# A change to a kernel

A Trainium2 kernel in Tile for eight cores. Each change is traced through the code before it is run; then its result is given, and at the end why.

## The reference

~~~python
import numpy as np
import jax
import jax.numpy as jnp
def _softmax(x, axis=-1):
    return jax.nn.softmax(x, axis=axis)
def _gelu(x):
    return jax.nn.gelu(x, approximate=True)
def _silu(x):
    return jax.nn.silu(x)
def _sigmoid(x):
    return jax.nn.sigmoid(x)
def _layernorm(x, axis=-1, eps=1e-05):
    m = jnp.mean(x, axis=axis, keepdims=True)
    v = jnp.var(x, axis=axis, keepdims=True)
    return (x - m) / jnp.sqrt(v + eps)
def _scatter_add(tgt, idx, src, axis=0):
    return tgt.at[idx].add(src)
def _segment_sum(src, seg, n):
    return jax.ops.segment_sum(src, seg, n)
kernel_name = 'mk_adj_resnorm_d2_adj_r2_eb3365'
def setup_float32(seed: int=0):
    np.random.seed(seed)
    _w = jnp.asarray
    def _rec_inputs():
        import jax
        import jax.numpy as jnp
        _gk = jax.random.key(0)
        x = 1.071e-05 + 0.05001 * jax.random.normal(jax.random.fold_in(_gk, 1), (3072, 128), jnp.float32)
        _a = jax.random.bernoulli(jax.random.fold_in(_gk, 2), 0.00520833, (3072, 3072))
        _a = jnp.logical_or(_a, jnp.eye(3072, dtype=bool))
        _af = _a.astype(jnp.float32)
        _af = _af * jax.random.uniform(jax.random.fold_in(_gk, 3), (3072, 3072), jnp.float32, 0.05, 0.00016276)
        adj = _af
        return (x, adj)
    x, adj = _rec_inputs()
    def _L0_gnn_setup():
        import jax, jax.numpy as jnp
        import numpy as np
        N = 3072
        H = 128
        HEADS = 2
        BLOCKS = 2
        TOPK = 3
        key = jax.random.key(0)
        ks = jax.random.split(key, 10)
        s = 0.05
        hidden = jax.random.normal(ks[0], (N, H), jnp.float32) * s
        A_Global = jax.random.uniform(ks[1], (N, N), jnp.float32) * (1.0 / N)
        w_h = jax.random.normal(ks[2], (3 * H, H), jnp.float32) * s
        w_hf = jax.random.normal(ks[3], (2 * H, H), jnp.float32) * s
        wq = jax.random.normal(ks[4], (BLOCKS, H, H), jnp.float32) * s
        wk = jax.random.normal(ks[5], (BLOCKS, H, H), jnp.float32) * s
        wv = jax.random.normal(ks[6], (BLOCKS, H, H), jnp.float32) * s
        ffn_w = jax.random.normal(ks[7], (BLOCKS, H, H), jnp.float32) * s
        ffn_b = jax.random.normal(ks[8], (BLOCKS, H), jnp.float32) * s
        return {'hidden': hidden, 'A_Global': A_Global, 'w_h': w_h, 'w_hf': w_hf, 'wq': wq, 'wk': wk, 'wv': wv, 'ffn_w': ffn_w, 'ffn_b': ffn_b}
    _L0_gnn_all = _L0_gnn_setup()
    _L0_gnn_in = {k: v for k, v in _L0_gnn_all.items() if k in ('w_h', 'w_hf', 'wq', 'wk', 'wv', 'ffn_w', 'ffn_b')}
    del _L0_gnn_all
    def _L1_gnn_setup():
        import jax, jax.numpy as jnp
        import numpy as np
        N, D_IN, D_HID, D_OUT, K = (5000, 128, 128, 128, 3)
        def cheb_conv(x, L, W, b):
            Tx0 = x
            out = Tx0 @ W[0]
            Tx1 = L @ x
            out = out + Tx1 @ W[1]
            for k in range(2, W.shape[0]):
                Tx2 = 2.0 * (L @ Tx1) - Tx0
                out = out + Tx2 @ W[k]
                Tx0, Tx1 = (Tx1, Tx2)
            return out + b
        key = jax.random.key(0)
        ks = jax.random.split(key, 4)
        x = jax.random.normal(ks[0], (N, D_IN), dtype=jnp.float32)
        L = jax.random.normal(ks[1], (N, N), dtype=jnp.float32) / jnp.sqrt(jnp.float32(N))
        W0 = jax.random.normal(ks[2], (K, D_IN, D_HID), dtype=jnp.float32) / jnp.sqrt(jnp.float32(D_IN))
        b0 = jnp.zeros((D_HID,), dtype=jnp.float32)
        W1 = jax.random.normal(ks[3], (K, D_HID, D_OUT), dtype=jnp.float32) / jnp.sqrt(jnp.float32(D_HID))
        b1 = jnp.zeros((D_OUT,), dtype=jnp.float32)
        return {'x': x, 'L': L, 'W0': W0, 'b0': b0, 'W1': W1, 'b1': b1}
    _L1_gnn_all = _L1_gnn_setup()
    _L1_gnn_in = {k: v for k, v in _L1_gnn_all.items() if k in ('W0', 'b0', 'W1', 'b1')}
    del _L1_gnn_all
    return {'x': x, 'adj': adj, 'L0_gnn_w_h': _L0_gnn_in['w_h'], 'L0_gnn_w_hf': _L0_gnn_in['w_hf'], 'L0_gnn_wq': _L0_gnn_in['wq'], 'L0_gnn_wk': _L0_gnn_in['wk'], 'L0_gnn_wv': _L0_gnn_in['wv'], 'L0_gnn_ffn_w': _L0_gnn_in['ffn_w'], 'L0_gnn_ffn_b': _L0_gnn_in['ffn_b'], 'L1_gnn_W0': _L1_gnn_in['W0'], 'L1_gnn_b0': _L1_gnn_in['b0'], 'L1_gnn_W1': _L1_gnn_in['W1'], 'L1_gnn_b1': _L1_gnn_in['b1']}
def reference_float32(x, adj, L0_gnn_w_h, L0_gnn_w_hf, L0_gnn_wq, L0_gnn_wk, L0_gnn_wv, L0_gnn_ffn_w, L0_gnn_ffn_b, L1_gnn_W0, L1_gnn_b0, L1_gnn_W1, L1_gnn_b1):
    import jax
    import jax.numpy as jnp
    def _L0_gnn_ref(hidden, A_Global, w_h, w_hf, wq, wk, wv, ffn_w, ffn_b):
        import jax, jax.numpy as jnp
        import numpy as np
        N = 3072
        H = 128
        HEADS = 2
        BLOCKS = 2
        TOPK = 3
        dh = H // HEADS
        corr = hidden @ hidden.T
        corr = corr / jnp.linalg.norm(corr, axis=1, keepdims=True)
        A = A_Global + corr
        hw = hidden @ w_h.T
        h0, h1, h2 = jnp.split(hw, 3, axis=-1)
        f = A @ h0 @ w_hf.T
        f0, f1 = jnp.split(f, 2, axis=-1)
        x = h2 + jax.nn.relu(f0 + h1) * f1
        def split_heads(z):
            return z.reshape(N, HEADS, dh).transpose(1, 0, 2)
        for b in range(BLOCKS):
            q = split_heads(x @ wq[b].T)
            k = split_heads(x @ wk[b].T)
            v = split_heads(x @ wv[b].T)
            score = jnp.tanh(jnp.einsum('hnd,hmd->hnm', q, k))
            att = jnp.einsum('hnm,hmd->hnd', score, v)
            att = att.transpose(1, 0, 2).reshape(N, H)
            x = x + jax.nn.relu(att @ ffn_w[b].T + ffn_b[b])
        fenzi = x @ x.T
        fl = jnp.sqrt(jnp.sum(x * x + 1e-06, axis=1, keepdims=True))
        cos_sim = jax.nn.softmax(fenzi / (fl @ fl.T), axis=-1)
        top_v, top_i = jax.lax.top_k(cos_sim, TOPK)
        cw = jax.nn.softmax(top_v, axis=-1)
        neighbor_sess = jnp.sum(cw[..., None] * x[top_i], axis=1)
        return neighbor_sess
    def _L1_gnn_ref(x, L, W0, b0, W1, b1):
        import jax, jax.numpy as jnp
        import numpy as np
        N, D_IN, D_HID, D_OUT, K = (5000, 128, 128, 128, 3)
        def cheb_conv(x, L, W, b):
            Tx0 = x
            out = Tx0 @ W[0]
            Tx1 = L @ x
            out = out + Tx1 @ W[1]
            for k in range(2, W.shape[0]):
                Tx2 = 2.0 * (L @ Tx1) - Tx0
                out = out + Tx2 @ W[k]
                Tx0, Tx1 = (Tx1, Tx2)
            return out + b
        h = jax.nn.elu(cheb_conv(x, L, W0, b0))
        h = jax.nn.elu(cheb_conv(h, L, W1, b1))
        return h
    x = _layernorm(x + _L0_gnn_ref(x, adj, L0_gnn_w_h, L0_gnn_w_hf, L0_gnn_wq, L0_gnn_wk, L0_gnn_wv, L0_gnn_ffn_w, L0_gnn_ffn_b), axis=-1)
    x = _layernorm(x + _L1_gnn_ref(x, adj, L1_gnn_W0, L1_gnn_b0, L1_gnn_W1, L1_gnn_b1), axis=-1)
    return x
_drawn_inputs = setup_float32
def setup_float32(seed=0):
    import zlib
    import numpy as np
    out = dict(_drawn_inputs(seed))
    spreads = {'L1_gnn_b0': (0.0, 0.1), 'L1_gnn_b1': (0.0, 0.1)}
    factors = {}
    for name, (base, spread) in spreads.items():
        noise = np.random.default_rng([zlib.crc32(name.encode()), seed]).standard_normal(out[name].shape)
        drawn = base * np.exp(spread * noise) if base else spread * noise
        out[name] = jnp.asarray(drawn.astype(out[name].dtype))
    for name, factor in factors.items():
        out[name] = (out[name] * factor).astype(out[name].dtype)
    return out
def setup_inputs():
    return {k: jnp.asarray(v).astype(jnp.bfloat16) for k, v in setup_float32(0).items()}
def reference(**inputs):
    out = reference_float32(**{k: v.astype(jnp.float32) for k, v in inputs.items()})
    return jax.tree.map(lambda v: v.astype(jnp.bfloat16), out)
~~~

## The kernel

This version passes the check below. Parts that the changes do not touch are left out, as marked.

~~~python
import concourse.bass as bass
from concourse import mybir
from concourse.masks import make_identity
BF = mybir.dt.bfloat16
F32 = mybir.dt.float32
ACT = mybir.ActivationFunctionType
ALU = mybir.AluOpType
R, T, P = 8, 3, 128
GROUPS = [list(range(8))]
ORDER = [(0, 0), (0, 1), (1, 0), (1, 1), (0, 2), (1, 2), (2, 0), (2, 1), (2, 2)]
ORDERED = {mybir.EngineType.PE, mybir.EngineType.Activation, mybir.EngineType.DVE, mybir.EngineType.Pool}
def input_shard_spec():
    return {"adj": (("core_a", "core_b", "hbm"), None)}
def kernel(tc, ins, outs):
    nc = tc.nc
    out = outs[0]
    with (
        tc.sbuf_pool(name="const", bufs=1) as cp,
        tc.sbuf_pool(name="work", bufs=2) as wp,
        tc.psum_pool(name="psum", bufs=2) as pp,
        tc.tile_pool(name="dram", bufs=1, space=bass.MemoryType.DRAM) as dp,
    ):
        Body(tc, nc, ins, out, cp, wp, pp, dp).run()
class Body:
    def __init__(self, tc, nc, ins, out, cp, wp, pp, dp):
        self.tc, self.nc, self.ins, self.out = tc, nc, ins, out
        self.cp, self.wp, self.pp, self.dp = cp, wp, pp, dp
    def c(self, shape, dt, name):
        return self.cp.tile(shape, dt, name=name, tag=name)
    def w(self, shape, dt, name, bufs=2):
        return self.wp.tile(shape, dt, name=name, tag=name, bufs=bufs)
    def bank(self, k, shape, dt, name):
        self.nps = getattr(self, "nps", 0) + 1
        return self.pp.tile(shape, dt, name=f"{name}_{self.nps}", tag=f"ps{self.nps}", bufs=1, offset=2048 * k)
    def big(self, shape, dt, name):
        self.kb = (getattr(self, "kb", -1) + 1) % len(self.slots)
        return self.bank(2 * self.slots[self.kb], shape, dt, name)
    def rot(self, shape, dt, name):
        self.kr = (getattr(self, "kr", -1) + 1) % len(self.rots)
        return self.bank(self.rots[self.kr], shape, dt, name)
    def att_ps(self, shape, dt, name):
        return self.bank(6, shape, dt, name)
    def misc(self, shape, dt, name="misc"):
        self.kmm = (getattr(self, "kmm", -1) + 1) % len(self.miscs)
        return self.bank(self.miscs[self.kmm], shape, dt, name)
    def m1(self, shape, dt, name):
        if self.late:
            self.km = 13 - getattr(self, "km", 6)
            return self.bank(self.km, shape, dt, name)
        return self.misc(shape, dt, name)
    def warm(self, n, rhs, lhs=None):
        ps = self.att_ps([P, 512], F32, "warm")
        for _ in range(n):
            self.nc.tensor.matmul(ps[:, :rhs.shape[-1]], rhs[:, :P] if lhs is None else lhs, rhs, start=True, stop=True)
    def load(self):
        nc, ins = self.nc, self.ins
# ... lines 57 to 71 left out
        sy.dma_start(out=self.A[1][:], in_=adj[:, 1, :])
        for n in ("wk", "wv", "wq", "ffn_w"):
            self.nat[n] = self.c([P, 2, P], BF, "nat_" + n)
            if n == "ffn_w":
# ... lines 76 to 86 left out
    def consts(self):
# ... lines 88 to 92 left out
        self.wz = self.c([P, P], BF, "wz")
        nc.vector.memset(self.wz[:], 0.5)
        self.mhalf = self.c([P, 1], F32, "mhalf")
        nc.vector.memset(self.mhalf[:], -0.5)
        self.mone = self.c([P, 1], F32, "mone")
        nc.vector.memset(self.mone[:], -1.0)
        self.xe = self.c([P, P + 1], F32, "xe")
        nc.vector.memset(self.xe[:, P:], (1e-6 * P) ** 0.5)
        self.ones = self.c([2, P], BF, "ones")
        nc.vector.memset(self.ones[:], 1.0)
        iot = self.c([P, 24], mybir.dt.int32, "iot")
        nc.gpsimd.iota(iot[:], pattern=[[1, 24]], base=0, channel_multiplier=0)
        self.iota = self.c([P, 24], F32, "iota")
# ... lines 106 to 114 left out
        self.xl = self.c([P, T * P], BF, "xl")
        nc.scalar.copy(
            self.xl[:], self.xall[:].rearrange("p r t f -> p r (t f)")[:, bass.ds(pid, 1), :].rearrange("p o f -> p (o f)")
        )
    def setup(self):
        nc = self.nc
        V, S, PE = nc.vector, nc.scalar, nc.tensor
        G = self.att_ps([P, 512], F32, "G")
        for i in range(24):
            s = self.xall[:, i // 3, i % 3, :]
            PE.matmul(G[:, :P], s, s, start=(i == 0), stop=(i == 23))
        Gf = self.c([P, P], F32, "Gf")
        V.tensor_copy(Gf[:], G[:, :P])
        ps = self.rot([P, 3, P], BF, "xlps")
        for c in range(T):
            PE.transpose(ps[:, c, :], self.xl[:, c * P:(c + 1) * P], self.idb[:])
        xlT = self.c([P, 3, P], BF, "xlT")
        xlTf = self.c([P, 3, P], F32, "xlTf")
        S.copy(xlTf[:], ps[:])
        self.adj_quarter(0, 0)
        self.adj_quarter(0, 1)
        gx = self.rot([P, T * P], F32, "Gx")
        for c in range(T):
            PE.matmul(gx[:, c * P:(c + 1) * P], xlTf[:, c, :], Gf[:], start=True, stop=True)
        cn2 = self.c([P, T], F32, "cn2")
        rcn = self.c([P, T], F32, "rcn")
        for c in range(T):
            junk = self.w([P, P], F32, "junk")
            V.tensor_tensor_reduce(junk[:], gx[:, c * P:(c + 1) * P], self.xl[:, c * P:(c + 1) * P], 1.0, 0.0, ALU.mult, ALU.add, cn2[:, c:c + 1])
        nc.gpsimd.tensor_tensor(rcn[:], cn2[:], self.mhalf[:].to_broadcast([P, T]), ALU.pow)
        S.copy(xlT[:], ps[:])
        self.adj_quarter(0, 2)
        self.adj_quarter(0, 3)
        wps = self.rot([P, 4, P], BF, "wtps")
        for i, src in enumerate((self.whf[:, 0, :], self.whf[:, 1, :], self.wh[:, 1, :], self.wh[:, 2, :])):
            PE.transpose(wps[:, i, :], src, self.idb[:])
        wt = self.c([P, 4, P], BF, "wt")
        V.tensor_copy(wt[:], wps[:])
        self.xlT, self.wt = xlT, wt
        self.gxs = self.c([P, T, P], F32, "gxs")
        for c in range(T):
            S.mul(self.gxs[:, c, :], gx[:, c * P:(c + 1) * P], rcn[:, c:c + 1])
    def attw(self, b):
        nc, V = self.nc, self.nc.vector
        ps = self.rot([P, 3, P], BF, f"wt_{b}")
        for i, n in enumerate(("wk", "wv", "wq")):
            nc.tensor.transpose(ps[:, i, :], self.nat[n][:, b, :], self.idb[:])
        wqd = self.c([P, 2, 2, 64], BF, f"wqd{b}")
        wkd = self.c([P, 2, 2, 64], BF, f"wkd{b}")
        wv = self.c([P, P], BF, f"wv{b}")
        hd = [ps[:, i, :].rearrange("p (h d) -> p h d", h=2) for i in (0, 2)]
        for d in range(2):
            (V.tensor_copy if b else nc.scalar.copy)(wkd[:, :, d, :], hd[0])
        V.tensor_copy(wv[:], ps[:, 1, :])
        for d in range(2):
            V.tensor_copy(wqd[:, :, d, :], hd[1])
        self.wqd.append(wqd)
        self.wkd.append(wkd)
        self.wv.append(wv)
    def ffw(self):
        ps = self.rot([P, 2, P], BF, "ffps")
        for b in range(2):
            self.nc.tensor.transpose(ps[:, b, :], self.nat["ffn_w"][:, b, :], self.idb[:])
        ff = self.c([P, 2, P], F32, "ff")
        self.nc.vector.tensor_copy(ff[:], ps[:])
        self.ffT = [ff[:, b, :] for b in range(2)]
        yield
        ps = self.rot([P, 2], F32, "bbps")
        self.nc.tensor.matmul(ps[:, 0:1], self.bb[:], self.ones[0:1, 0:1], start=True, stop=True)
        self.nc.tensor.matmul(ps[:, 1:2], self.fb[:, 0, :], self.ones[0:1, 0:1], start=True, stop=True)
        self.b0T = self.c([P, 1], F32, "b0T")
        self.nc.vector.tensor_copy(self.b0T[:], ps[:, 0:1])
        self.nfb = self.c([P, 1], F32, "nfb")
        self.nc.vector.tensor_scalar(self.nfb[:], ps[:, 1:2], -1.0, None, ALU.mult)
        yield
        ps = self.rot([P, P], F32, "fbps")
        self.nc.tensor.matmul(ps[:], self.ones[0:1, :], self.fb[:, 1, :], start=True, stop=True)
        self.fbb = self.c([P, P], F32, "fbb")
        self.nfbb = self.c([P, P], F32, "nfbb")
        self.nc.vector.tensor_copy(self.fbb[:], ps[:])
        self.nc.vector.tensor_scalar(self.nfbb[:], ps[:], -1.0, None, ALU.mult)
        yield
        ctr = self.c([P, P], BF, "ctr")
        self.nc.gpsimd.tensor_scalar(ctr[:], self.idb[:], -1.0 / P, None, ALU.add)
        ps = self.rot([P, P], F32, "W2cps")
        self.nc.tensor.matmul(ps[:], ctr[:], self.W2x[0][:], start=True, stop=True)
        self.W2c = self.c([P, P], BF, "W2c")
        self.nc.vector.tensor_copy(self.W2c[:], ps[:])
        yield
    def adj_quarter(self, c, u):
        nc = self.nc
        A = self.A[c][:].rearrange("q (r p t) -> q r t p", r=R, t=T)
        if u == 0:
            self.adjT.append(self.c([P, R, T, P], BF, f"adjT{c}"))
        ps = self.rot([P, 2 * T, P], BF, "adjps")
        for i in range(2):
            for t in range(T):
                nc.tensor.transpose(ps[:, i * T + t, :], A[:, u * 2 + i, t, :], self.idb[:])
        dst = self.adjT[c][:, u * 2:u * 2 + 2, :, :].rearrange("p r t n -> p (r t) n")
        (nc.vector.tensor_copy if u % 2 and (c, u) != (2, 3) else nc.scalar.copy)(dst, ps[:])
    def y_part(self, c, hook=None):
        nc, PE = self.nc, self.nc.tensor
        Y = self.rot([P, P], F32, "Yps")
        for i in range(24):
            if i == 12 and hook:
                hook()
            if c == 0 and i == 12:
                Wps = self.rot([P, 2 * P], F32, "Wps")
                PE.matmul(Wps[:], self.wh[:, 0, :], self.wt[:, 0:2, :].rearrange("p a b -> p (a b)"), start=True, stop=True)
                self.Wf = self.c([P, 2 * P], F32, "Wf")
                nc.vector.tensor_copy(self.Wf[:], Wps[:])
            PE.matmul(Y[:], self.xall[:, i // T, i % T, :], self.adjT[c][:, i // T, i % T, :], start=(i == 0), stop=False)
        PE.matmul(Y[:], self.gxs[:, c, :], self.idf[:], start=False, stop=True)
        Yf = self.w([P, P], F32, "Yf")
        nc.vector.tensor_copy(Yf[:], Y[:])
        self.Yf[c] = Yf
    def f_part(self, c):
        nc, PE, V = self.nc, self.nc.tensor, self.nc.vector
        f0 = self.rot([P, P], F32, "f0")[:]
        f12 = self.rot([P, 2, P], F32, "f12")
        f1, f2 = f12[:, 0, :], f12[:, 1, :]
        PE.matmul(f0, self.wt[:, 2, :], self.xlT[:, c, :], start=True, stop=False)
        PE.matmul(f2, self.wt[:, 3, :], self.xlT[:, c, :], start=True, stop=True)
        PE.matmul(f0, self.Wf[:, :P], self.Yf[c][:], start=False, stop=True)
        r0 = self.w([P, P], F32, "r0")
        V.tensor_scalar(r0[:], f0, 0.0, None, ALU.max)
        PE.matmul(f1, self.Wf[:, P:], self.Yf[c][:], start=True, stop=True)
        t1 = self.w([P, P], F32, "t1")
        V.tensor_tensor(t1[:], r0[:], f1, ALU.mult)
        xh = self.w([P, P], BF, "xTh", bufs=3)
        V.tensor_tensor(xh[:], t1[:], f2, ALU.add)
        xT = self.c([P, P], F32, f"x0_{c}")
        V.tensor_tensor(xT[:], t1[:], f2, ALU.add)
        self.xT[c], self.xh[c] = xT, xh
    def send(self, dst, src, sem, pat):
        self.nsend += 1
        self.cc.remote_dma_broadcast_einops(dst, src, remote_sem=sem, repeat=pat, local_sem=self.s_loc)
        self.sent.append(src)
    def prepare(self, b, c):
        nc, V = self.nc, self.nc.vector
        xh = self.xh[c]
        kk = self.misc([P, 3 * P], F32, "kk")
        for h in range(2):
            nc.tensor.matmul(kk[:, h * P:(h + 1) * P], self.wkd[b][:, h, :, :].rearrange("p a d -> p (a d)"), xh[:], start=True, stop=True)
        nc.tensor.matmul(kk[:, 2 * P:], xh[:], self.wv[b][:], start=True, stop=True)
        kv = self.c([P, 3 * P], BF, f"kv{b}{c}")
        V.tensor_copy(kv[:], kk[:])
        self.send(self.KV[b][c][:], kv[:, :2 * P], self.s_kv[b][c], "R p f -> S p R f")
        self.cc.wait_inc(self.s_kv[b][c], 16, acquire=[self.KV[b][c][:]])
        self.send(self.VV[b][c][:], kv[:, 2 * P:], self.s_vv[b][c], "R p f -> S p R f")
        self.cc.wait_inc(self.s_vv[b][c], 16, acquire=[self.VV[b][c][:]])
        xlo = self.w([P, P], BF, "xTl")
        V.tensor_tensor(xlo[:], self.xT[c][:], xh[:], ALU.subtract)
        yield
        qps = self.misc([P, 2 * P], F32, "qps")
        for h in range(2):
            w = self.wqd[b][:, h, :, :].rearrange("p a d -> p (a d)")
            nc.tensor.matmul(qps[:, h * P:(h + 1) * P], w, xh[:], start=True, stop=False)
            nc.tensor.matmul(qps[:, h * P:(h + 1) * P], w, xlo[:], start=False, stop=True)
        QQ = self.c([P, 2 * P], BF, f"QQ{b}{c}")
        V.tensor_copy(QQ[:], qps[:])
        V.tensor_tensor(QQ[64:, :], qps[64:, :], QQ[64:, :], ALU.subtract)
        self.QQ[b, c] = QQ
        yield
    def epilogue(self, b, c, att):
        nc, V = self.nc, self.nc.vector
        last = (b, c) == (1, T - 1)
        cp = nc.scalar.copy if last else V.tensor_copy
        af = self.w([P, P], F32, "af")
        cp(af[:], att)
        if b == 0:
            xpb = self.w([P, P], F32, "xpb")
            V.tensor_scalar(xpb[:], self.xT[c][:], self.nfb[:], None, ALU.subtract)
        yield 2 if b else 3
        if last:
            self.km = 6
        ps = self.m1([P, P], F32, "aT")[:]
        nc.tensor.transpose(ps, af[:], self.idf[:])
        if last:
            yield 0
            z = self.m1([P, P], F32, "z")
            nc.tensor.matmul(z[:], self.ones[0:1, :], self.fb[:, b, :], start=True, stop=False)
        aT = self.w([P, P], F32, "aTs")
        cp(aT[:], ps)
        yield 2
        if not last:
            z = self.m1([P, P], F32, "z")
        if b == 0:
            nc.tensor.matmul(z[:], self.ffT[b], aT[:], start=True, stop=True)
            xh = self.w([P, P], BF, "xTh", bufs=3)
            V.scalar_tensor_tensor(xh[:], z[:], self.nfb[:], xpb[:], ALU.max, ALU.add)
            xT = self.c([P, P], F32, f"x1_{c}")
            V.scalar_tensor_tensor(xT[:], z[:], self.nfb[:], xpb[:], ALU.max, ALU.add)
            self.xT[c], self.xh[c] = xT, xh
            yield 2
            for _ in self.prepare(1, c):
# ... lines 311 to 315 left out
            if c < T - 1:
                V.tensor_tensor(xn[:], xp[:], self.fbb[:], ALU.add)
            else:
                V.tensor_copy(xn[:], xp[:])
            self.xN[c] = xn
            return
        x = self.xe[:, :P] if last else self.c([P, P], F32, f"x2_{c}")
        zm = self.w([P, P], F32, "zm")
        junk = self.w([P, P], F32, "junk")
# ... lines 325 to 329 left out
        if last:
# ... lines 331 to 336 left out
            nc.scalar.mul(xn[:], x[:], rfl[:])
        else:
            nc.tensor.matmul(z[:], aT[:], self.ffT[b], start=True, stop=True)
            V.tensor_tensor(zm[:], z[:], self.nfbb[:], ALU.max)
            yield 1
            V.tensor_tensor(x[:], zm[:], self.xN[c][:], ALU.add)
# ... lines 343 to 349 left out
        ps = self.m1([P, P], F32, "xnT")
# ... lines 351 to 354 left out
        hi, lo = (x[:] for x in self.XN[c])
        self.send(hi, xs[:, :P], self.s_xn[c][0], "R p f -> S p R f")
        self.cc.wait_inc(self.s_xn[c][0], 16, acquire=[hi])
        yield 1 if last else 0
        V.tensor_tensor(xs[:, P:], ps[:], xs[:, :P], ALU.subtract)
        self.xns[c] = xs
        self.send(lo, xs[:, P:], self.s_xn[c][1], "R p f -> S p R f")
        self.cc.wait_inc(self.s_xn[c][1], 16, acquire=[lo])
        self.xb.append(xb)
        for i in ((), (0, 1), (2,))[c]:
            self.send(self.XD[i * R * P:(i + 1) * R * P, :].rearrange("(r p) f -> r p f", r=R), self.xb[i][:], self.s_xd, "R p f -> S R p f")
        if last:
            self.cc.wait_inc(self.s_xd, 48, acquire=[self.XD[:, :]])
    def advance(self, g):
        d = next(g, None)
        if d is None:
            self.side.remove(g)
        else:
            self.due[g] = self.half + d
    def halfstep(self):
        self.half += 1
        while due := [g for g in self.side if self.due[g] <= self.half]:
            for g in due:
                self.advance(g)
    def score(self, un):
        nc = self.nc
        b, c, t, u = un
        sc = self.big([P, 4, 2, P], F32, "sc")
        for i in range(4):
            for h in range(2):
                nc.tensor.matmul(sc[:, i, h, :], self.KV[b][t][:, u * 4 + i, h * P:(h + 1) * P], self.QQ[b, c][:, h * P:(h + 1) * P], start=True, stop=True)
        S = self.w([P, 4, 2, P], BF, "S", bufs=4)
        nc.scalar.activation(S[:], sc[:], ACT.Tanh)
        return S
    def av(self, un, S):
        nc = self.nc
        b, c, t, u = un
        if (b, c) not in self.att:
            self.att[b, c] = self.bank(5 + (b + c) % 2, [P, P], F32, "att")
            self.seen[b, c] = 0
        att = self.att[b, c]
        for i in range(4):
            for h in range(2):
                k = self.seen[b, c]
                self.seen[b, c] += 1
                nc.tensor.matmul(
                    att[:, h * 64:(h + 1) * 64], S[:, i, h, :],
                    self.VV[b][t][:, u * 4 + i, h * 64:(h + 1) * 64],
                    start=(k == 0), stop=(k == 47), skip_group_check=True,
                )
        if self.seen[b, c] == 48:
            g = self.epilogue(b, c, att[:])
            self.side.append(g)
            self.advance(g)
    def unit(self):
        un = self.units.pop(0)
        self.pend.append((un, self.score(un)))
        self.halfstep()
        if len(self.pend) > 2:
            self.av(*self.pend.pop(0))
        self.halfstep()
    def fill(self, n, data, k=3):
        ps = self.bank(k, [P, 512], F32, "fill")
        for _ in range(n):
            self.nc.tensor.matmul(ps[:], self.idb[:], data[:, :512], start=True, stop=True)
    def attention(self):
        while len(self.units) > 1:
            self.unit()
        un = self.units.pop(0)
        self.pend.append((un, self.score(un)))
    def cos(self):
        nc, V = self.nc, self.nc.vector
        self.slots = [0, 1, 2]
        self.cand = [self.c([P, T, 8], F32, f"cand{c}") for c in range(T)]
        self.ci = [self.c([P, T, 8], mybir.dt.uint32, f"ci{c}") for c in range(T)]
        self.Zt = [self.c([P, T], F32, f"Zt{c}") for c in range(T)]
        self.kb = 1
        exs = [self.c([P, 1024], BF, f"ex{i}") for i in range(2)]
        def mm(i, ps, *parts):
            c, t = ORDER[i]
            lh, ll = self.xns[c][:, :P], self.xns[c][:, P:]
            hi, lo = self.XN[t]
            for part, u in parts:
                w = slice(u * 4, (u + 1) * 4)
                if part == "hi":
                    nc.tensor.matmul(ps[:, u, :], lh, hi[:, w, :], start=True, stop=False)
                    nc.tensor.matmul(ps[:, u, :], ll, hi[:, w, :], start=False, stop=False)
                else:
                    nc.tensor.matmul(ps[:, u, :], lh, lo[:, w, :], start=False, stop=True)
        def vmax(i, ps):
            c, t = ORDER[i]
            V.max(self.cand[c][:, t, :], ps[:].rearrange("p a b -> p (a b)"))
        def soft(i, ps):
            c, t = ORDER[i]
            nm = self.w([P, 1], F32, "nm")
            nc.scalar.mul(nm[:], self.cand[c][:, t, 0:1], -1.0)
            nc.scalar.activation(exs[i % 2][:], ps[:].rearrange("p a b -> p (a b)"), ACT.Exp, bias=nm[:], scale=1.0, accum_out=self.Zt[c][:, t:t + 1])
        def index(i, ps):
            c, t = ORDER[i]
            V.max_index(self.ci[c][:, t, :], self.cand[c][:, t, :], ps[:].rearrange("p a b -> p (a b)"))
        n = len(ORDER)
        ps = [None] * n
        def scan(i):
            ps[i] = self.big([P, 2, 512], F32, "cosps")
            mm(i, ps[i], ("hi", 0), ("hi", 1), ("lo", 0), ("lo", 1))
        def to(g, mark):
            while next(g) != mark:
                pass
        def zipped(gs, mark):
            gs = list(gs)
            while gs:
                for g in list(gs):
                    if next(g) == mark:
                        gs.remove(g)
        top = {c: self.top3(c) for c in range(T)}
        self.halfstep()
        ps[0] = self.big([P, 2, 512], F32, "cosps")
        self.miscs = [7]
        while self.side:
# ... lines 474 to 479 left out
        vmax(0, ps[0])
        ps[1] = self.big([P, 2, 512], F32, "cosps")
        mm(1, ps[1], ("hi", 0), ("hi", 1))
        self.advance(tail)
# ... lines 484 to 491 left out
        index(1, ps[1])
        ps[3] = self.big([P, 2, 512], F32, "cosps")
        mm(3, ps[3], ("hi", 0))
        self.advance(tail)
# ... lines 496 to 506 left out
        vmax(4, ps[4])
        to(g0, "max")
        index(4, ps[4])
        to(g0, "rank")
# ... lines 511 to 514 left out
        for _ in range(2):
            next(g0)
        to(g1, "max")
        to(g0, "A")
        index(5, ps[5])
# ... lines 520 to 544 left out
        index(6, ps[6])
        to(g2, "max")
        to(g0, "S")
        index(7, ps[7])
# ... lines 549 to 562 left out
    def top3(self, c):
        nc, V = self.nc, self.nc.vector
        cand, Zt = self.cand[c], self.Zt[c]
        cf = cand[:].rearrange("p t e -> p (t e)")
        v8 = self.w([P, 8], F32, "v8")
        V.max(v8[:], cf)
        yield "max"
        nv = self.w([P, 1], F32, "nv")
        nc.scalar.mul(nv[:], v8[:, 0:1], -1.0)
# ... lines 572 to 574 left out
        nc.scalar.activation(e3[:], v8[:, 0:3], ACT.Exp, bias=nv[:], scale=1.0)
        pos = self.w([P, 8], mybir.dt.uint32, "pos")
        V.max_index(pos[:], v8[:], cf)
        yield "rank"
        posf = self.w([P, 3], F32, "posf")
        ofs = self.w([P, 3], mybir.dt.uint32, "ofs")
        if c == T - 1:
            yield "pos"
# ... lines 583 to 588 left out
        def pick(k):
            junk = self.w([P, 24], F32, "junk24")
            idxf.append(self.w([P, 1], F32, f"idxf{k}"))
            V.scalar_tensor_tensor(junk[:], self.iota[:], posf[:, k:k + 1], ci, ALU.is_equal, ALU.mult, accum_out=idxf[k][:])
        def gather(k):
            idx = self.w([P, 1], mybir.dt.uint32, f"idx{k}")
            V.tensor_tensor(idx[:], idxf[k][:], ofs[:, k:k + 1], ALU.add)
            g = self.w([P, P], BF, f"nb{k}", bufs=3)
            nc.gpsimd.indirect_dma_start(
                out=g[:], out_offset=None, in_=self.XD[:, :],
                in_offset=bass.IndirectOffsetOnAxis(ap=idx[:], axis=0),
            )
            nb.append(g)
# ... lines 602 to 611 left out
        Z = self.w([P, 1], F32, "Z")
# ... lines 613 to 635 left out
        own = self.bank((6, 7, 6)[c], [P, 3, P], F32, "yps")
        two = self.bank(5, [P, 3, P], F32, "ypsT") if c else own
        y, yT, up = own[:, 0, :], two[:, 1, :], two[:, 2, :]
        xl = self.xl[:, c * P:(c + 1) * P]
# ... lines 640 to 645 left out
        ys = self.w([P, P], BF, "ysT")
        mv, rs = yield from self.stats(self.st[c], y, lambda: nc.scalar.copy(ys[:], yT[:]))
        yield "S"
        nc.tensor.matmul(up[:], ys[:], self.W2c[:], start=True, stop=True)
        yield "D"
        u = self.c([P, P], BF, f"u0{c}")
        nc.scalar.mul(u[:], up[:], rs[:])
        self.send(self.U[0][c][:], u[:], self.s_u[0][c], "R p f -> S p R f")
        self.cc.wait_inc(self.s_u[0][c], 16, acquire=[self.U[0][c][:]])
        yield "E"
        xb = self.w([P, P], BF, "xcb", bufs=3)
        V.tensor_scalar(xb[:], y[:], mv[:, 0:1], rs[:], ALU.subtract, ALU.mult)
        yield
        x1 = self.c([P, P], F32, f"xr_{c}")
        V.tensor_scalar(x1[:], y[:], mv[:, 0:1], rs[:], ALU.subtract, ALU.mult)
        self.x1[c] = x1
        yield "F"
        ps = self.bank((3, 4, 7)[c], [P, P], BF, "xcT")
        nc.tensor.transpose(ps[:], xb[:], self.idb[:])
        xT = self.c([P, P], BF, f"xcT0{c}")
        nc.scalar.copy(xT[:], ps[:])
        self.xcT[0][c] = xT
        yield "G"
    def stats(self, st, y, also):
        nc, V = self.nc, self.nc.vector
        V.bn_stats(st[:, 0:6], y[:])
        also()
        yield
        mv = self.w([P, 2], F32, "mv", bufs=3)
        V.bn_aggr(mv[:], st[:])
        rs = self.w([P, 1], F32, "rs", bufs=3)
        nc.gpsimd.tensor_tensor(rs[:], mv[:, 1:2], self.mhalf[:], ALU.pow)
        yield
        return mv, rs
    def conv_in(self, l, c, xT):
        nc = self.nc
        self.xcT[l][c] = xT
        up = self.bank((6, 7, 6)[c], [P, P], F32, "ups")
        nc.tensor.matmul(up[:], xT[:], self.W2x[l][:], start=True, stop=True)
        u = self.c([P, P], BF, f"u{l}{c}")
        nc.scalar.copy(u[:], up[:])
        self.send(self.U[l][c][:], u[:], self.s_u[l][c], "R p f -> S p R f")
        self.cc.wait_inc(self.s_u[l][c], 16, acquire=[self.U[l][c][:]])
    def accs(self, base):
        return [dict(ps=self.bank(base + c, [P, P], F32, "acc"), n=0) for c in range(T)]
    def mm(self, a, l, r, last):
        self.nc.tensor.matmul(a["ps"][:], l, r, start=(a["n"] == 0), stop=last)
        a["n"] += 1
    def extra(self, a, pairs):
        for l, r in pairs:
            self.mm(a, l, r, False)
    def parts(self, acc, src, transposed, *order):
        for c, t in order:
            for r in range(R):
                a, s = self.adjT[c][:, r, t, :], src[t][:, r, :]
                l, m = (s, a) if transposed else (a, s)
                self.mm(acc[c], l, m, t == T - 1 and r == R - 1)
    def l1(self):
        nc, V = self.nc, self.nc.vector
        W, U, Y = self.W, self.U, self.Y
        x0, x1 = self.xcT
        def fin_y(l, c, acc):
            y = self.c([P, P], BF, f"yy{l}{c}")
            nc.scalar.copy(y[:], acc[c]["ps"][:])
            self.send(Y[l][c][:], y[:], self.s_y[l][c], "R p f -> S p R f")
            self.cc.wait_inc(self.s_y[l][c], 16, acquire=[Y[l][c][:]])
        def elu(c, acc):
            a = acc[c]["ps"][:]
            e = self.w([P, P], F32, "elu", bufs=3)
            nc.scalar.activation(e[:], a, ACT.Exp, bias=self.b0T[:], scale=1.0)
            e2 = self.w([P, P], F32, "elu2", bufs=3)
            V.tensor_scalar(e2[:], e[:], 1.0, -1.0, ALU.min, ALU.add)
            hT = self.c([P, P], BF, f"xcT1{c}")
            V.scalar_tensor_tensor(hT[:], a, self.b0T[:], e2[:], ALU.add, ALU.max)
            return hT
        def out(c, acc):
            a = acc[c]["ps"][:]
            e = self.w([P, P], F32, "elu", bufs=3)
            nc.scalar.activation(e[:], a, ACT.Exp, bias=self.mone[:], scale=1.0)
            yield
            h = self.w([P, P], F32, "hh", bufs=3)
            V.scalar_tensor_tensor(h[:], e[:], 1.0, a, ALU.min, ALU.max)
            yield
            y = self.w([P, P], F32, "yo", bufs=3)
            V.tensor_tensor(y[:], h[:], self.x1[c][:], ALU.add)
            yield
            st = self.st[T + c]
            V.bn_stats(st[:, 0:6], y[:])
            yield
            mv = self.w([P, 2], F32, "mv3", bufs=3)
            V.bn_aggr(mv[:], st[:])
            rs = self.w([P, 1], F32, "rs3", bufs=3)
            if c == T - 1:
                rv = self.w([P, 1], F32, "rv3")
                V.reciprocal(rv[:], mv[:, 1:2])
                nc.scalar.activation(rs[:], rv[:], ACT.Sqrt)
            else:
                nc.gpsimd.tensor_tensor(rs[:], mv[:, 1:2], self.mhalf[:], ALU.pow)
            yield
            yield
            o = self.c([P, P], BF, f"o{c}")
            V.tensor_scalar(o[:], y[:], mv[:, 0:1], rs[:], ALU.subtract, ALU.mult)
            self.send(self.O[:, :, c, :], o[:], self.s_o[c], "R p f -> S p R f")
            self.cc.wait_inc(self.s_o[c], 16, acquire=[self.O[:, :, c, :]])
            yield
        A = self.accs(0)
# ... lines 752 to 779 left out
        B = self.accs(3)
# ... lines 781 to 790 left out
        C = self.accs(0)
# ... lines 792 to 802 left out
        D = self.accs(3)
# ... lines 804 to 810 left out
        self.parts(D, Y[1], False, (1, 0), (1, 1), (1, 2))
        next(g[1])
        self.parts(D, Y[1], False, (2, 0), (2, 1), (2, 2))
        ov = self.out[:, :].rearrange("(r p t) f -> p r t f", r=R, t=T)
        for i in (0, 0, 0, 0, 0, 1, 1, 0, 1, 1, 1, 2, 2, 2, 1):
            next(g[i])
        nc.sync.dma_start(out=ov[:, :6, 0:2, :], in_=self.O[:, :6, 0:2, :])
        for _ in g[2]:
            pass
        nc.sync.dma_start(out=ov[:, :6, 2, :], in_=self.O[:, :6, 2, :])
        nc.scalar.dma_start(out=ov[:, 6:, :, :], in_=self.O[:, 6:, :, :])
    def run(self):
        nc, tc = self.nc, self.tc
        self.xT, self.xh, self.xN, self.QQ, self.xns, self.x1 = {}, {}, {}, {}, {}, {}
        self.fy, self.Yf, self.att, self.side = {}, {}, {}, []
        self.xcT = [{}, {}]
        self.seen = {}
        self.xb = []
        self.late = False
        self.due, self.half = {}, 0
        self.miscs = [7, 6]
        self.slots, self.rots = [0, 1], [0, 1, 2, 3, 4, 5]
        self.units = [(b, c, t, u) for b in range(2) for c, t in ORDER for u in range(2)]
        self.pend = []
        self.KV = [[self.c([P, R, 2 * P], BF, f"KV{b}{t}") for t in range(T)] for b in range(2)]
        self.VV = [[self.c([P, R, P], BF, f"VV{b}{t}") for t in range(T)] for b in range(2)]
        self.XN = [[self.c([P, R, P], BF, f"XN{t}{i}") for i in range(2)] for t in range(T)]
        self.XD = self.dp.tile([T * R * P, P], BF, name="XD")
        self.U = [[self.c([P, R, P], BF, f"U{l}{t}") for t in range(T)] for l in range(2)]
        self.Y = [[self.c([P, R, P], BF, f"Y{l}{t}") for t in range(T)] for l in range(2)]
        self.O = self.c([P, R, T, P], BF, "O")
        bufs = [x[:] for b in (*self.KV, *self.VV) for x in b] + [x[:] for g in self.XN for x in g] + [self.XD[:, :]]
        bufs += [x[:] for g in (*self.U, *self.Y) for x in g] + [self.O[:]]
        self.b1 = self.c([2, P], BF, "b1")
        nc.vector.memset(self.b1[:], 1.0)
        self.load()
        with tc.manual_schedule(engines=ORDERED):
            self.consts()
            with tc.collective(replica_groups=GROUPS, shared_outs=bufs, sems=35) as cc:
                self.cc = cc
                s = iter(cc.sems)
                self.s_kv = [[next(s) for _ in range(T)] for _ in range(2)]
                self.s_vv = [[next(s) for _ in range(T)] for _ in range(2)]
                self.s_xn = [[next(s) for _ in range(2)] for _ in range(T)]
                self.s_xd = next(s)
                self.s_u = [[next(s) for _ in range(T)] for _ in range(2)]
                self.s_y = [[next(s) for _ in range(T)] for _ in range(2)]
                self.s_o = [next(s) for _ in range(T)]
                self.s_loc = next(s)
                self.nsend, self.sent = 0, []
                self.body()
                cc.wait_inc(
                    self.s_loc, self.nsend * nc.gpsimd.remote_dma_broadcast_local_sem_inc,
                    acquire_for_writing=self.sent, block_collective=True,
                )
    def body(self):
        nc = self.nc
        self.adjT, self.wqd, self.wkd, self.wv = [], [], [], []
        self.setup()
        p = [self.prepare(0, c) for c in range(T)]
        self.y_part(0)
        self.adj_quarter(1, 0)
        self.f_part(0)
        self.attw(0)
        self.adj_quarter(1, 1)
        self.adj_quarter(1, 2)
        next(p[0])
        self.adj_quarter(1, 3)
        self.y_part(1, lambda: next(p[0]))
        self.adj_quarter(2, 0)
        self.f_part(1)
        self.adj_quarter(2, 1)
        self.adj_quarter(2, 2)
        next(p[1])
        self.adj_quarter(2, 3)
        self.rots = [4, 5]
        self.unit()
        self.y_part(2, lambda: (self.unit(), next(p[1])))
        self.unit()
        self.rots = [4, 6]
        self.miscs = [7]
        self.f_part(2)
        self.rots = [4]
        self.unit()
        self.unit()
        self.miscs = [4]
        next(p[2])
        self.miscs = [7]
        self.unit()
        self.W02, self.W2x = [], []
        for l in range(2):
            n = self.c([P, P], BF, f"W02{l}")
            nc.gpsimd.tensor_tensor(n[:], self.W[l][:, 0, :], self.W[l][:, 2, :], ALU.subtract)
            self.W02.append(n)
            n = self.c([P, P], BF, f"W2x{l}")
            nc.gpsimd.tensor_scalar(n[:], self.W[l][:, 2, :], 2.0, None, ALU.mult)
            self.W2x.append(n)
        self.attw(1)
        ff = self.ffw()
        for g in (ff, ff, ff, p[2], ff):
            self.unit()
            next(g)
        self.miscs = [4, 7]
        self.attention()
        self.rots = [4, 5]
        self.cos()
        self.l1()
~~~

## The check

Each version is built for the chip and then run in the instruction-level simulator with its race detector on. The run must end, and the outputs must be finite and agree with the reference within bounds. A version can fail by a data race, a semaphore race, a deadlock, NaN or inf, wrong values, a read of memory that it has not written, or a refusal by the build. The simulator fills memory that was never written with NaN and refuses most reads of bytes that still belong to an earlier tile. Tile gives a tile its slot at its first write; tiles of one tag take their slots in the order in which the code first writes them, while other ready work may be reordered; a deadlock over slots is found when the kernel is built.

## Change 1, to the kernel above

~~~diff
--- before.py
+++ after.py
@@ -159,18 +159,9 @@
         ps = self.rot([P, 3, P], BF, f"wt_{b}")
         for i, n in enumerate(("wk", "wv", "wq")):
             nc.tensor.transpose(ps[:, i, :], self.nat[n][:, b, :], self.idb[:])
-        wqd = self.c([P, 2, 2, 64], BF, f"wqd{b}")
-        wkd = self.c([P, 2, 2, 64], BF, f"wkd{b}")
-        wv = self.c([P, P], BF, f"wv{b}")
-        hd = [ps[:, i, :].rearrange("p (h d) -> p h d", h=2) for i in (0, 2)]
-        for d in range(2):
-            (V.tensor_copy if b else nc.scalar.copy)(wkd[:, :, d, :], hd[0])
-        V.tensor_copy(wv[:], ps[:, 1, :])
-        for d in range(2):
-            V.tensor_copy(wqd[:, :, d, :], hd[1])
-        self.wqd.append(wqd)
-        self.wkd.append(wkd)
-        self.wv.append(wv)
+        kvq = self.c([P, 3, P], BF, f"kvq{b}")
+        (V.tensor_copy if b else nc.scalar.copy)(kvq[:], ps[:])
+        self.kvq.append(kvq)
     def ffw(self):
         ps = self.rot([P, 2, P], BF, "ffps")
         for b in range(2):
@@ -253,27 +244,23 @@
     def prepare(self, b, c):
         nc, V = self.nc, self.nc.vector
         xh = self.xh[c]
-        kk = self.misc([P, 3 * P], F32, "kk")
-        for h in range(2):
-            nc.tensor.matmul(kk[:, h * P:(h + 1) * P], self.wkd[b][:, h, :, :].rearrange("p a d -> p (a d)"), xh[:], start=True, stop=True)
-        nc.tensor.matmul(kk[:, 2 * P:], xh[:], self.wv[b][:], start=True, stop=True)
-        kv = self.c([P, 3 * P], BF, f"kv{b}{c}")
+        kk = self.misc([P, 2 * P], F32, "kk")
+        nc.tensor.matmul(kk[:, :P], self.kvq[b][:, 0, :], xh[:], start=True, stop=True)
+        nc.tensor.matmul(kk[:, P:], xh[:], self.kvq[b][:, 1, :], start=True, stop=True)
+        kv = self.c([P, 2 * P], BF, f"kv{b}{c}")
         V.tensor_copy(kv[:], kk[:])
-        self.send(self.KV[b][c][:], kv[:, :2 * P], self.s_kv[b][c], "R p f -> S p R f")
+        self.send(self.KV[b][c][:], kv[:, :P], self.s_kv[b][c], "R p f -> S p R f")
         self.cc.wait_inc(self.s_kv[b][c], 16, acquire=[self.KV[b][c][:]])
-        self.send(self.VV[b][c][:], kv[:, 2 * P:], self.s_vv[b][c], "R p f -> S p R f")
+        self.send(self.VV[b][c][:], kv[:, P:], self.s_vv[b][c], "R p f -> S p R f")
         self.cc.wait_inc(self.s_vv[b][c], 16, acquire=[self.VV[b][c][:]])
         xlo = self.w([P, P], BF, "xTl")
         V.tensor_tensor(xlo[:], self.xT[c][:], xh[:], ALU.subtract)
         yield
-        qps = self.misc([P, 2 * P], F32, "qps")
-        for h in range(2):
-            w = self.wqd[b][:, h, :, :].rearrange("p a d -> p (a d)")
-            nc.tensor.matmul(qps[:, h * P:(h + 1) * P], w, xh[:], start=True, stop=False)
-            nc.tensor.matmul(qps[:, h * P:(h + 1) * P], w, xlo[:], start=False, stop=True)
-        QQ = self.c([P, 2 * P], BF, f"QQ{b}{c}")
+        qps = self.misc([P, P], F32, "qps")
+        nc.tensor.matmul(qps[:], self.kvq[b][:, 2, :], xh[:], start=True, stop=False)
+        nc.tensor.matmul(qps[:], self.kvq[b][:, 2, :], xlo[:], start=False, stop=True)
+        QQ = self.c([P, P], BF, f"QQ{b}{c}")
         V.tensor_copy(QQ[:], qps[:])
-        V.tensor_tensor(QQ[64:, :], qps[64:, :], QQ[64:, :], ALU.subtract)
         self.QQ[b, c] = QQ
         yield
     def epilogue(self, b, c, att):
@@ -379,11 +366,12 @@
     def score(self, un):
         nc = self.nc
         b, c, t, u = un
-        sc = self.big([P, 4, 2, P], F32, "sc")
+        sc = self.big([P, 2, 4, P], F32, "sc")
         for i in range(4):
             for h in range(2):
-                nc.tensor.matmul(sc[:, i, h, :], self.KV[b][t][:, u * 4 + i, h * P:(h + 1) * P], self.QQ[b, c][:, h * P:(h + 1) * P], start=True, stop=True)
-        S = self.w([P, 4, 2, P], BF, "S", bufs=4)
+                d = slice(h * 64, (h + 1) * 64)
+                nc.tensor.matmul(sc[:, h, i, :], self.KV[b][t][d, u * 4 + i, :], self.QQ[b, c][d, :], start=True, stop=True)
+        S = self.w([P, 2, 4, P], BF, "S", bufs=4)
         nc.scalar.activation(S[:], sc[:], ACT.Tanh)
         return S
     def av(self, un, S):
@@ -398,7 +386,7 @@
                 k = self.seen[b, c]
                 self.seen[b, c] += 1
                 nc.tensor.matmul(
-                    att[:, h * 64:(h + 1) * 64], S[:, i, h, :],
+                    att[:, h * 64:(h + 1) * 64], S[:, h, i, :],
                     self.VV[b][t][:, u * 4 + i, h * 64:(h + 1) * 64],
                     start=(k == 0), stop=(k == 47), skip_group_check=True,
                 )
@@ -832,7 +820,7 @@
         self.slots, self.rots = [0, 1], [0, 1, 2, 3, 4, 5]
         self.units = [(b, c, t, u) for b in range(2) for c, t in ORDER for u in range(2)]
         self.pend = []
-        self.KV = [[self.c([P, R, 2 * P], BF, f"KV{b}{t}") for t in range(T)] for b in range(2)]
+        self.KV = [[self.c([P, R, P], BF, f"KV{b}{t}") for t in range(T)] for b in range(2)]
         self.VV = [[self.c([P, R, P], BF, f"VV{b}{t}") for t in range(T)] for b in range(2)]
         self.XN = [[self.c([P, R, P], BF, f"XN{t}{i}") for i in range(2)] for t in range(T)]
         self.XD = self.dp.tile([T * R * P, P], BF, name="XD")
@@ -865,7 +853,7 @@
                 )
     def body(self):
         nc = self.nc
-        self.adjT, self.wqd, self.wkd, self.wv = [], [], [], []
+        self.adjT, self.kvq = [], []
         self.setup()
         p = [self.prepare(0, c) for c in range(T)]
         self.y_part(0)
~~~

### Trace

1. The hunks in order.
   - `attw`: three tiles (`wqd`, `wkd`, `wv`) and their five copies become one `kvq{b}` [128,3,128] bf16, filled by one copy on ScalarE (b=0) or VectorE (b=1).
   - `prepare`, first half: `kk` shrinks from 384 to 256 fp32 columns, `kv` to 256 bf16, and the K send to 128 columns.
   - `prepare`, second half: `qps` and `QQ` shrink to 128 columns, and the subtraction into `QQ[64:, :]` is removed.
   - `score`: `sc` and `S` go from [P,4,2,P] to [P,2,4,P], and operands become 64-partition slices.
   - `av`: the `S` index follows.
   - `run`: `KV` shrinks to [P,R,P]. `body`: the list initialisation is renamed.

2. `attw`. Who writes `kvq` before `prepare` reads it? The three transposes fill `ps[:, i, :]` for wk, wv, wq, and one copy of all 384 bf16 columns fills slots 0, 1 and 2. `prepare` reads slot 0 for K, 1 for V and 2 for Q, which matches. The PSUM tile is 768 bytes in one bank. A bf16 PSUM read is legal on ScalarE and VectorE, and the output is SBUF. `attw(0)` runs before the first `next(p[0])`. `attw(1)` precedes the block-1 epilogues that call `prepare(1, c)`. The printed lines hold no remaining reader of `wqd`, `wkd` or `wv`. The name is new, with one buffer per b, and both stay live without rotation.

3. Does moving the query copy from VectorE to ScalarE form a cycle in the manual order? At b=0 the ScalarE copy waits only for three transposes issued just before it. These need `nat` and `idb`, loaded earlier. The K matmul waits for that copy. No wait points backwards, and the b=1 copy stays on VectorE.

4. `prepare`, K and V. `matmul` gives lhsT.T @ rhs. With `kvq[:,0,:]` as [in,out] and `xh` as [feature,node], `kk[:, :P]` is K transposed: 128 head dimensions on partitions, head 0 on 0–63 and head 1 on 64–127. `kk[:, P:]` has `xh` stationary and is V by node. Both use `start=True` in one bank. The second clears the written-bits of the first, not its data, and no later matmul adds to the first, so the copy reads both whole. 256 fp32 is 1024 bytes, inside a bank.

5. The sends. `kv[:, :P]` is [128,128], eight replicas make [128,8,128], and `KV` now has that shape. The V send has had exactly that shape, with pattern "R p f -> S p R f", and its wait is also 16. Would a smaller K payload change the count? The V send of equal shape waits for 16 on its own semaphore, and K keeps a separate one. `nsend` still counts one per call, so the closing local wait keeps its total. `self.sent` keeps the sliced `kv` sources, which are `c` tiles and are never overwritten.

6. `score`, addressing. For h=0, `d` is 0:64; for h=1, 64:128. Both operands take the same slice, so starts match at 0 and 64, and K=64 contracts one head. For (b,c,t,u)=(0,0,0,0), i=0, h=1: K from rank 0, partitions 64–127, against Q head 1. For u=1, i=3 the rank is 7, the last of R=8. The output has key nodes on partitions and query nodes on columns, as `av` needs for its stationary operand.

7. Are two row tiles now writing one bank at once? The Trainium skill's PSUM page says that writes from different row tiles to one bank collide and that software must separate them. In `sc` [P,2,4,P], one h block is 4×128×4 = 2048 bytes, one bank. With slot 0, h=0 goes to bank 0 and h=1 to bank 1; with slot 1, banks 2 and 3. Consecutive matmuls alternate head and therefore bank. Within one unit a bank sees only one row tile; the loop i=0..3 for h=0 stays on rows 0–63. Across units, the next writer of a slot waits for the Tanh that read it. The reordering of `sc` is what closes this question; the old order would have mixed heads in each bank.

8. Tanh reads 4096 bytes over two banks, with the same total as before, and writes `S` in the same layout. `S` keeps four buffers of 2048 bytes, with at most three pending units. `av` reads `S[:, h, i, :]`, the same head as its V columns. The first `av` matmul has `start=True` and clears the bank; head 1's first matmul has start false, finds clear bits and overwrites. That is unchanged.

9. Space: `KV` and the weights shrink in SBUF, and PSUM tiles do not grow. Nothing is added.

10. Values. What did the removed line compute? Before, both 64-partition halves of each head's K were the same numbers, because `wkd` was duplicated. `QQ[:64]` was bf16(q), and `QQ[64:]` became q − bf16(q). A K=128 contraction therefore gave k·(q_hi + q_lo): q to about 16 bits. Now `V.tensor_copy(QQ[:], qps[:])` alone supplies q, rounded to 8 significant bits. The second matmul with `xlo` still refines q in PSUM, but the rounding at `QQ` follows it, leaving a relative rounding error of about 0.1% rms per element.

11. Is that no worse than K's own bf16 rounding? K's error differs for each of 3072 keys, and the sum over keys averages it by about sqrt(3072) ≈ 55. A query's error is the same for every key in its row. With tanh nearly linear (q about 0.02, scores about 0.003), it passes as δq·(KᵀV) without averaging. In block 1 the ffn bias gives all rows a common part, so KᵀV is large: roughly 3072 × 0.02 × 0.02 ≈ 1.2 per entry. The attention row, near 0.2, carries about 0.1% error, giving x2 an error near 1e-4 on about 0.1.

12. Does 0.1% in x2 matter? Its output selects three neighbours by cosine over 3072 rows. The gap between third and fourth cosine is estimated at 5e-4 to 1e-3, and the cosine error at about 1e-4. A noticeable share of rows, perhaps one in ten, can exchange a neighbour. A third of the neighbour mean then changes in those rows, about ten percent before the layer norm, and `l1` carries it on. The code itself spends three matmuls per tile in `mm` on hi/lo parts of `XN` to avoid a cosine error of similar size, and the f32 `xT`, `aT` and `ff` serve the same end. The bounds are not printed, so this is likely rather than certain.

13. The left-out parts of `cos`, `top3` and `epilogue` show no changed lines, and the verdict does not rest on them.

14. Weighing: ordering, banks, shapes and semaphores close; the 64-row matmuls are the riskiest new access and the per-head bank in step 7 closes them. What remains is the lost low half of q, coherent along each row and feeding a discrete top-3 choice. The forecast is finite outputs that drift past the bounds through exchanged neighbours, with a real chance that the bounds absorb them.

Verdict before the run: it gives wrong values (chance of passing: 39 in 100).

### Result

The version gave wrong values.

~~~text
AssertionError: relative error 3.082854e-02 > 2e-2
assert 0.03082853585418935 < 0.02
~~~

## Trying a fix

Steps 10 to 12 found this: `V.tensor_copy(QQ[:], qps[:])` drops q's low half, and the relative error becomes 3.082854e-02, over the 2e-2 bound. The repair tried here returns that half on each head's own 64 partitions, so that `KV` and `kvq` stay small.

~~~diff
--- before.py
+++ after.py
@@ -260,6 +260,7 @@
         nc.tensor.matmul(qps[:], self.kvq[b][:, 2, :], xh[:], start=True, stop=False)
         nc.tensor.matmul(qps[:], self.kvq[b][:, 2, :], xlo[:], start=False, stop=True)
-        QQ = self.c([P, P], BF, f"QQ{b}{c}")
-        V.tensor_copy(QQ[:], qps[:])
+        QQ = self.c([P, 2 * P], BF, f"QQ{b}{c}")
+        V.tensor_copy(QQ[:, :P], qps[:])
+        V.tensor_tensor(QQ[:, P:], qps[:], QQ[:, :P], ALU.subtract)
         self.QQ[b, c] = QQ
         yield
@@ -371,5 +372,6 @@
             for h in range(2):
                 d = slice(h * 64, (h + 1) * 64)
-                nc.tensor.matmul(sc[:, h, i, :], self.KV[b][t][d, u * 4 + i, :], self.QQ[b, c][d, :], start=True, stop=True)
+                nc.tensor.matmul(sc[:, h, i, :], self.KV[b][t][d, u * 4 + i, :], self.QQ[b, c][d, :P], start=True, stop=False)
+                nc.tensor.matmul(sc[:, h, i, :], self.KV[b][t][d, u * 4 + i, :], self.QQ[b, c][d, P:], start=False, stop=True)
         S = self.w([P, 2, 4, P], BF, "S", bufs=4)
         nc.scalar.activation(S[:], sc[:], ACT.Tanh)
~~~

Each score is again k·(q_hi + q_lo), summed in fp32 over two 64-row matmuls, the same terms as before the change. The second follows the first directly on the same columns, so it finds their written-bits set and adds; each head keeps its own bank. `QQ` returns to its former 256 columns, and no semaphore count moves. The remaining risk is a second source of error hidden behind the first, which the unchanged arithmetic elsewhere makes small. Chance of passing: 92 in 100.

The patched version passed the check.

The run passed. It confirms that the low half of q brings the error back inside the bound, not where the error grew; the patched version was not run on a chip. The patch cures the fault and adds no wait between cores. It gives up the smaller `QQ` and the single matmul per head and replica in `score`: a unit again takes one subtraction's output as well, in 16 matmuls instead of 8. `KV`, `kvq` and the K send stay small. Its two hunks depend on each other and were tested together.

## Why change 1 failed

The rule comes from the code's arithmetic: a bf16 value keeps 8 significant bits, and a remainder kept beside it must still reach the same sum. Before the change, the repeated head columns in `wkd` and `wqd` gave the remainder its own 64 partitions in the contraction. A 128-column bf16 `QQ` has no room for the low half on a chip either, so a like loss is expected there.

The trace in hindsight. Step 10 decided it, step 11 supplied why the error stays coherent, and step 12 its likely path into the top-3 choice. Step 2 has a false detail: it says that block-1 epilogues call `prepare(1, c)`, but the call stands under `if b == 0:`, so the block-0 epilogues make it. Its conclusion holds, because `attw(1)` still comes before them. The sizes in steps 10 to 12 (0.1% rms, 0.02, 1.2, 1e-4, one row in ten) are estimates that no run shows. On step 7's bank question, the check reported nothing against the patched version, which keeps the same `sc` layout and adds a second matmul on the same rows and columns; that settles nothing about the chip.

To carry over. When a change drops a remainder term from a hi/lo bf16 pair, work out the bits that remain in that operand, whether the later sum averages the error, and whether a discrete selection follows.
